# A change to a kernel

A Trainium2 kernel in Tile for eight cores. Each change is traced through the code before it is run; then its result is given, and at the end why.

## The inputs

From the reference program:

~~~python
kernel_name = 'mk_recurrent_d1_jaxref_r2_1e5ea2'
~~~

The reference program's inputs, by name, type and shape, before any split over the cores:

~~~text
L0_attn_x: bfloat16 [16, 1024, 512]
L0_attn_W_el: bfloat16 [512, 24]
L0_attn_b_el: bfloat16 [24]
L0_attn_W_le: bfloat16 [24, 512]
L0_attn_b_le: bfloat16 [512]
L0_ffn_router_w: bfloat16 [8, 512]
L0_ffn_expert_weights: bfloat16 [8, 512, 512]
~~~

## The kernel

This version passes the check below.

~~~python
import math
import numpy as np
import concourse.bass as bass
import concourse.tile as tile
from concourse import mybir
from concourse.replica_groups import logical_to_physical_core_id, get_dma_mask_from_physical
from concourse.libnrt import PhysicalAddress
BF = mybir.dt.bfloat16
F16 = mybir.dt.float16
F32 = mybir.dt.float32
I32 = mybir.dt.int32
U32 = mybir.dt.uint32
A = mybir.AluOpType
AF = mybir.ActivationFunctionType
X = mybir.AxisListType.X
_GOLAY_A = np.array([[1, 1, 1, 0, 1, 1, 1, 0, 0, 0, 1, 1], [1, 1, 0, 1, 1, 1, 0, 0, 0, 1, 1, 0], [1, 0, 1, 1, 1, 0, 0, 0, 1, 1, 0, 1], [0, 1, 1, 1, 0, 0, 0, 1, 1, 0, 1, 1], [0, 0, 0, 0, 1, 1, 1, 1, 1, 1, 1, 1], [1, 1, 1, 1, 0, 0, 0, 0, 0, 0, 0, 0], [0, 0, 0, 0, 1, 1, 1, 1, 0, 0, 0, 0], [1, 1, 0, 0, 1, 1, 0, 0, 1, 1, 0, 0], [1, 0, 1, 0, 1, 0, 1, 0, 1, 0, 1, 0], [0, 1, 0, 1, 0, 1, 0, 1, 0, 1, 0, 1], [1, 0, 0, 1, 1, 0, 0, 1, 1, 0, 0, 1], [0, 1, 1, 0, 0, 1, 1, 0, 0, 1, 1, 0]], dtype=np.float32)
N0 = 9
ND, T = 1, 16
NT = ND + T
U = 2 * T + 7
LEAD = 8
CHUNKS = [(0, 1), (1, 3), (3, 5), (5, 7), (7, 9), (9, 11), (11, 13), (13, 15), (15, 16), (16, 17)]
EARLY = 4
LANDED = (NT - CHUNKS[EARLY][0]) * 7 * 512
SHARED = 136 * 512
class Region:
    def __init__(self, tile_, start):
        self.tile_, self.top, self.rings = tile_, start, {}
    def tile(self, shape, dt, name, bufs=1):
        if name not in self.rings:
            n = 1
            for k in shape[1:]:
                n *= k
            n = n * (2 if dt in (F32, I32) else 1)
            self.rings[name] = [self.top, n, 0]
            self.top += (n + 31) // 32 * 32 * bufs
            assert self.top <= SHARED, (name, self.top)
        ring = self.rings[name]
        o = ring[0] + ring[2] % bufs * ((ring[1] + 31) // 32 * 32)
        ring[2] += 1
        ap = self.tile_[:, o:o + ring[1]]
        if dt != BF:
            ap = ap.bitcast(dt)
        if len(shape) == 2:
            return ap
        names = "abcd"[:len(shape) - 1]
        return ap.rearrange("p (" + " ".join(names) + ") -> p " + " ".join(names), **dict(zip(names, shape[1:])))
def input_shard_spec():
    return {}
def _tables():
    n = np.arange(512)
    basis = np.zeros((512, 512))
    f = np.zeros(512)
    row = 0
    for k in range(257):
        s = math.sqrt((1.0 if k in (0, 256) else 2.0) / 512)
        basis[row] = s * np.cos(2 * np.pi * ((n * k) % 512) / 512)
        f[row] = k / 512.0
        row += 1
        if 0 < k < 256:
            basis[row] = s * np.sin(2 * np.pi * ((n * k) % 512) / 512)
            f[row] = k / 512.0
            row += 1
    assert row == 512
    ka = (f.astype(np.float32) + np.float32(1e-8)).astype(np.float32)
    H = np.concatenate([_GOLAY_A.T, np.eye(12, dtype=np.float32)], axis=1)
    hb = np.zeros((128, 128))
    ob = np.zeros((128, 128))
    for j in range(4):
        hb[32 * j:32 * j + 24, 32 * j:32 * j + 12] = H.T
        ob[32 * j:32 * j + 12, 32 * j:32 * j + 12] = 1.0
    t16 = basis.reshape(4, 128, 512).transpose(1, 0, 2).reshape(128, 2048).astype(np.float16)
    lx = np.log(np.array([2.0, 4.0, 8.0, 16.0, 32.0], dtype=np.float32)).astype(np.float64)
    den = 5 * np.sum(lx * lx) - np.sum(lx) ** 2
    coef = -(5 * lx - np.sum(lx)) / den
    ka4 = ka.reshape(4, 128).T
    p = np.arange(128)
    tok = p[:, None] + 128 * np.arange(16)[None]
    rev8 = np.tile((8.0 - np.arange(8))[None], (128, 1))
    e = 8 * p[:, None] + np.arange(8)[None]
    msk = np.stack([(e < c) * 1.0 for c in (4, 16, 64, 256, 1024)], axis=1)
    mean = msk / np.array([4.0, 16.0, 64.0, 256.0, 1024.0])[None, :, None]
    rowm = ((p[:, None] // 64) == (p[None, :] // 64)) / 512.0
    t32 = np.concatenate([ka4, ka4 * ka4, np.tile(coef[None], (128, 1)), rev8, tok, msk.reshape(128, 40), mean.reshape(128, 40), rowm, np.ones((128, 128))], axis=1).astype(np.float32)
    trim = (p[:, None] < p[None, :]) * 1.0 - 1.0
    iota = np.tile(p[None], (128, 1))
    tb = np.concatenate([np.eye(128), hb, ob, trim, np.ones((128, 128)), iota, iota[:, :64] + 1, (p % 8)[:, None]], axis=1).astype(np.float32)
    return t16, t32, tb
def kernel(tc, ins, outs):
    nc = tc.nc
    v = nc.vector
    x_in = ins["L0_attn_x"][:, :, :].flatten_outer_dims()
    out = outs[0][:, :, :].flatten_outer_dims()
    w_el, b_el = ins["L0_attn_W_el"], ins["L0_attn_b_el"]
    w_le, b_le = ins["L0_attn_W_le"], ins["L0_attn_b_le"]
    w_r, w_e = ins["L0_ffn_router_w"], ins["L0_ffn_expert_weights"]
    t16, t32, tb = _tables()
    d16 = nc.inline_tensor(t16, name="tab16")
    d32 = nc.inline_tensor(t32, name="tab32")
    db = nc.inline_tensor(tb.astype(mybir.dt.np(BF)), name="tabb")
    xscr = nc.dram_tensor("xscr", [T * 128, 512], BF)
    yscr = nc.dram_tensor("yscr", [U * 128, 512], BF)
    early = [nc.dram_tensor(f"land{i}", [8, 128, (t1 - t0) * 512], BF) for i, (t0, t1) in enumerate(CHUNKS[:EARLY])]
    with (
        tc.sbuf_pool(name="one", bufs=1) as one,
        tc.psum_pool(name="pt", bufs=2) as pt,
        tc.psum_pool(name="p1", bufs=1) as p1,
        tc.psum_pool(name="pe", bufs=2) as pe,
        tc.psum_pool(name="ps", bufs=2) as ps,
    ):
        pid = nc.partition_id()
        xd = one.tile([128, 8], BF, name="xd")
        nc.scalar.dma_start(out=xd[:], in_=x_in[0:2, :].rearrange("r (q j) -> (r q) j", j=8))
        tab32 = one.tile([128, 373], F32, name="tab32")
        nc.scalar.dma_start(out=tab32[:], in_=d32[:, :])
        ka, ka2, coef, rev8, tokid = tab32[:, 0:4], tab32[:, 4:8], tab32[:, 8:13], tab32[:, 13:21], tab32[:, 21:37]
        msk, mean1 = (tab32[:, 37 + 40 * i:77 + 40 * i].rearrange("p (a b) -> p a b", b=8) for i in range(2))
        rowm, ones32 = tab32[:, 117:245], tab32[:, 245:373]
        tabb = one.tile([128, 833], BF, name="tabb")
        nc.scalar.dma_start(out=tabb[:], in_=db[:, :])
        ident, hb, ob, trim, ones = (tabb[:, 128 * i:128 * i + 128] for i in range(5))
        iota, iota1, ecol = tabb[:, 640:768], tabb[:, 768:832], tabb[:, 832:833]
        wr = one.tile([8, 512], BF, name="wr")
        nc.scalar.dma_start(out=wr[:], in_=w_r[:, :])
        AT = one.tile([128, 4, 512], F16, name="AT")
        gA = one.tile([128, 4, 512], F16, name="gA")
        PQ = one.tile([128, 2, 2, 256], F16, name="PQ")
        ww = one.tile([128, 3, 2, 24], F16, name="ww")
        wlf = one.tile([128, 4, 512], F16, name="wlf")
        CW = one.tile([128, 4, 32], F16, name="CW")
        W = one.tile([128, 8, 4, 512], BF, name="W")
        both = one.tile([128, SHARED], BF, name="both")
        wel = one.tile([128, 4, 24], BF, name="wel")
        wrT = one.tile([128, 4, 8], BF, name="wrT")
        wle = one.tile([128, 4, 512], BF, name="wle")
        belb = one.tile([128, 1], BF, name="belb")
        bel = one.tile([128, 1], F32, name="bel")
        def land(i, r):
            if i < EARLY:
                return early[i][r]
            t0, t1 = CHUNKS[i]
            o = ((t0 - CHUNKS[EARLY][0]) * 7 + (r - 1) * (t1 - t0)) * 512
            return both[:, o:o + (t1 - t0) * 512]
        def program(m):
            nt = NT if m else N0
            mem = Region(both, 0 if m else LANDED)
            def tl(shape, name, dt=F32):
                return mem.tile(shape, dt, f"{name}_{m}")
            xs, sv = (mem.tile([128, nt, 512], BF, k) for k in ("xs", "sv"))
            xT = mem.tile([128, 4, nt * 128], BF, "xT")
            if m:
                xv = x_in[bass.ds((pid + 6) % 7 * (NT * 128), NT * 128), :].rearrange("(p j) d -> p j d", p=128)
            else:
                xv = x_in[7 * NT * 128:7 * NT * 128 + N0 * 128, :].rearrange("(p j) d -> p j d", p=128)
            cuts = [0, 1, 5, 9, 13, 17] if m else [0, 3, 6, 9]
            groups = list(zip(cuts[:-1], cuts[1:]))
            for i, (t0, t1) in enumerate(groups):
                nc.sync.dma_start(out=xs[:, t0:t1, :], in_=xv[:, t0:t1, :])
            nc.sync.dma_start(out=AT[:], in_=d16[:, :].rearrange("p (c m) -> p c m", c=4))
            for e in range(8):
                nc.sync.dma_start(out=W[:, e], in_=w_e[e].rearrange("(c p) o -> p c o", p=128))
            nc.sync.dma_start(out=wel[:], in_=w_el[:, :].rearrange("(c p) o -> p c o", p=128))
            nc.gpsimd.memset(wle[:], 0.0)
            nc.gpsimd.memset(belb[:], 1.0)
            nc.gpsimd.memset(CW[:], 0.0)
            for j in range(4):
                nc.sync.dma_start(out=wle[32 * j:32 * j + 24, j, :], in_=w_le[:, :])
                nc.sync.dma_start(out=wle[32 * j + 24:32 * j + 25, j, :], in_=b_le[:].rearrange("(o d) -> o d", o=1))
                nc.sync.dma_start(out=belb[32 * j:32 * j + 24, :], in_=b_el[:].rearrange("(d o) -> d o", o=1))
            mhalf = tl([128, 1], "mhalf")
            nc.gpsimd.memset(mhalf[:], -0.5)
            def rstd(rs, var, power):
                nc.gpsimd.tensor_scalar(rs, var, 1e-5, None, op0=A.add)
                nc.gpsimd.tensor_tensor(rs, rs, power, op=A.pow)
            G = nc.gpsimd if m else v
            rs1, dc, sq, ss = tl([128, 1], "rsum"), tl([128, 8], "dc"), tl([128, 8], "sq"), tl([128, 1], "ss")
            v.tensor_reduce(rs1[:], xd[:], axis=X, op=A.add)
            pm = p1.tile([128, 16], F32, name="sm")
            nc.tensor.matmul(pm[:, 0:1], lhsT=rowm, rhs=rs1[:], start=True, stop=True)
            v.tensor_scalar(dc[:], xd[:], pm[:, 0:1], None, op0=A.subtract)
            v.scalar_tensor_tensor(sq[:], dc[:], 1.0, dc[:], op0=A.mult, op1=A.mult, accum_out=ss[:])
            nc.tensor.matmul(pm[:, 1:2], lhsT=rowm, rhs=ss[:], start=True, stop=True)
            rd = tl([128, 1, 1], "rd")
            v.tensor_copy(ss[:], pm[:, 1:2])
            rstd(rd[:, 0, :], ss[:], mhalf[:])
            G.tensor_scalar(dc[:], dc[:], rd[:, 0, :], None, op0=A.mult)
            m5, c5, g5, cnt = tl([128, 5, 8], "m5"), tl([128, 5], "c5"), tl([128, 5, 8], "g5"), tl([128, 5], "cnt")
            dcb = dc[:].unsqueeze(1).to_broadcast([128, 5, 8])
            G.tensor_tensor(m5[:], dcb, mean1, op=A.mult)
            v.tensor_reduce(c5[:], m5[:], axis=X, op=A.add)
            nc.tensor.matmul(pm[:, 2:7], lhsT=ones32, rhs=c5[:], start=True, stop=True)
            v.tensor_tensor(g5[:], dcb, pm[:, 2:7].unsqueeze(2).to_broadcast([128, 5, 8]), op=A.is_gt)
            G.tensor_tensor(g5[:], g5[:], msk, op=A.mult)
            v.tensor_reduce(c5[:], g5[:], axis=X, op=A.add)
            nc.tensor.matmul(pm[:, 8:13], lhsT=ones32, rhs=c5[:], start=True, stop=True)
            v.tensor_scalar_max(cnt[:], pm[:, 8:13], 1.0)
            order, fence = [], {}
            def filter_rows():
                nc.scalar.activation(cnt[:], cnt[:], AF.Ln)
                G.tensor_tensor(cnt[:], cnt[:], coef, op=A.mult)
                D, od, aa, bb = (tl([128, 1], k) for k in ("D", "od", "aa", "bb"))
                v.tensor_reduce(D[:], cnt[:], axis=X, op=A.add)
                G.tensor_scalar(D[:], D[:], 1.0, 2.0, op0=A.max, op1=A.min)
                G.tensor_scalar(od[:], D[:], 0.2, 1.0, op0=A.mult, op1=A.add)
                G.tensor_tensor(od[:], od[:], D[:], op=A.mult)
                G.tensor_scalar(aa[:], D[:], 0.5, 1.0, op0=A.mult, op1=A.add)
                G.tensor_scalar_mul(bb[:], D[:], 0.1)
                th, gk = tl([128, 2, 4], "th"), tl([128, 4], "gk")
                G.tensor_scalar(th[:, 0, :], ka, aa[:], od[:], op0=A.mult, op1=A.add)
                G.tensor_scalar(th[:, 0, :], th[:, 0, :], -1.0, math.pi, op0=A.mult, op1=A.add)
                G.tensor_scalar(th[:, 1, :], ka2, bb[:], od[:], op0=A.mult, op1=A.add)
                G.tensor_tensor(th[:, 1, :], th[:, 1, :], ka, op=A.subtract)
                G.tensor_scalar(th[:, 1, :], th[:, 1, :], -1.0, math.pi / 2, op0=A.mult, op1=A.add)
                sin = nc.scalar.activation(th[:], th[:], AF.Sin)
                order.append(sin.ins)
                G.tensor_tensor(gk[:], th[:, 0, :], th[:, 1, :], op=A.mult)
                for c in range(4):
                    nc.scalar.activation(gA[:, c, :], AT[:, c, :], AF.Copy, scale=gk[:, c:c + 1])
            def build_c():
                nc.gpsimd.tensor_tensor(wlf[:, :, 0:256], wle[:, :, 0:256], wle[:, :, 256:512], op=A.add)
                nc.gpsimd.tensor_tensor(wlf[:, :, 256:512], wle[:, :, 0:256], wle[:, :, 256:512], op=A.subtract)
                nc.gpsimd.tensor_tensor(ww[:, 0], wel[:, 0:2, :], wel[:, 2:4, :], op=A.add)
                nc.gpsimd.tensor_tensor(ww[:, 1], wel[:, 0:2, :], wel[:, 2:4, :], op=A.subtract)
                nc.gpsimd.tensor_tensor(ww[:, 2], wel[:, 2:4, :], wel[:, 0:2, :], op=A.subtract)
                for mc in range(2):
                    pc = ps.tile([128, 512], F32, name="ps")
                    for c in range(4):
                        nc.tensor.matmul(pc[:], lhsT=AT[:, c, mc * 128:(mc + 1) * 128], rhs=gA[:, c, :], start=c == 0, stop=c == 3)
                    half = mem.tile([128, 512], F32, "half")
                    nc.scalar.activation(half, pc[:], AF.Copy, scale=0.5)
                    v.tensor_tensor(PQ[:, 0, mc, :], half[:, 0:256], half[:, 256:512], op=A.add)
                    v.tensor_tensor(PQ[:, 1, mc, :], half[:, 0:256], half[:, 256:512], op=A.subtract)
                pcw = p1.tile([128, 4, 24], F32, name="sm")
                for mc in range(4):
                    o = mc % 2 * 128
                    for q in range(2):
                        for c in range(2):
                            nc.tensor.matmul(pcw[:, mc, :], lhsT=PQ[:, q, c, o:o + 128], rhs=ww[:, q * (1 + mc // 2), c, :], start=q + c == 0, stop=q + c == 2)
                v.tensor_copy(CW[:, :, 0:24], pcw[:])
            pw = pt.tile([128, 4, 8], BF, name="tp")
            for c in range(4):
                nc.tensor.transpose(pw[:, c, :], wr[:, c * 128:(c + 1) * 128], ident[0:8, 0:8])
            v.tensor_copy(wrT[:], pw[:])
            def tsl(t):
                return slice(t * 128, (t + 1) * 128)
            pls = {}
            sts = {}
            def stats(g):
                t0, t1 = groups[g]
                n = t1 - t0
                st, mv, rs = (mem.tile([128, n, k], F32, f"{nm}{m}{n}", 2) for nm, k in (("st", 6), ("mv", 2), ("rs", 1)))
                for j in range(n):
                    v.bn_stats(st[:, j, :], xs[:, t0 + j, :])
                    v.bn_aggr(mv[:, j, :], st[:, j, :])
                    yield
                rstd(rs[:], mv[:, :, 1:2], mhalf[:].unsqueeze(1).to_broadcast([128, n, 1]))
                sts[g] = (mv, rs)
            def ln(g, other=()):
                t0, t1 = groups[g]
                n = t1 - t0
                mv, rs = sts[g]
                other = iter(other)
                xn = mem.tile([128, n, 512], BF, f"xn{m}{n}", 3 if n > 3 else 2)
                key = ("sp" if g and m else g)
                if key not in pls:
                    pls[key] = p1.tile([128, T if key == "sp" else n, 8], F32, name="pl")
                pl, off = pls[key], (ND if key == "sp" else t0)
                for j in range(n):
                    t = t0 + j
                    next(other, None)
                    v.tensor_scalar(xn[:, j, :], xs[:, t, :], mv[:, j, 0:1], rs[:, j, :], op0=A.subtract, op1=A.mult)
                    tp = pt.tile([128, 4, 128], BF, name="tp")
                    for c in range(4):
                        nc.tensor.transpose(tp[:, c, :], xn[:, j, c * 128:(c + 1) * 128], ident)
                    nc.scalar.copy(xT[:, :, tsl(t)], tp[:])
                    for c in range(4):
                        logit = nc.tensor.matmul(pl[:, t - off, :], lhsT=xT[:, c, tsl(t)], rhs=wrT[:, c, :], start=c == 0, stop=c == 3)
                fence["ln"] = logit.ins
                for _ in other:
                    pass
                if key == "sp":
                    nc.scalar.dma_start(out=xscr[(t0 - ND) * 128:(t1 - ND) * 128, :].rearrange("(j p) d -> p j d", p=128), in_=xn[:])
            def top2(pl, n, tag):
                def t_(shape, name, dt=F32):
                    return tl(shape, name + tag, dt)
                def bc(ap):
                    return ap.unsqueeze(2).to_broadcast([128, n, 8])
                mx, d = t_([128, n], "mx"), t_([128, n, 8], "d")
                v.tensor_reduce(mx[:], pl[:], axis=X, op=A.max)
                v.tensor_tensor(d[:], pl[:], bc(mx[:]), op=A.subtract)
                ky, km = t_([128, n, 8], "ky"), t_([128, n], "km")
                OH = t_([128, 2, n, 8], "OH", BF)
                rv = rev8.unsqueeze(1).to_broadcast([128, n, 8])
                v.scalar_tensor_tensor(ky[:], d[:], 0.0, rv, op0=A.is_equal, op1=A.mult)
                v.tensor_reduce(km[:], ky[:], axis=X, op=A.max)
                v.tensor_tensor(OH[:, 0], ky[:], bc(km[:]), op=A.is_equal)
                d2, m2, kz, kn = t_([128, n, 8], "dd"), t_([128, n], "m2"), t_([128, n, 8], "kz"), t_([128, n], "kn")
                v.scalar_tensor_tensor(d2[:], OH[:, 0], -3e38, d[:], op0=A.mult, op1=A.add)
                v.tensor_reduce(m2[:], d2[:], axis=X, op=A.max)
                v.tensor_tensor(kz[:], d2[:], bc(m2[:]), op=A.is_equal)
                v.tensor_tensor(kz[:], kz[:], rv, op=A.mult)
                v.tensor_reduce(kn[:], kz[:], axis=X, op=A.max)
                v.tensor_tensor(OH[:, 1], kz[:], bc(kn[:]), op=A.is_equal)
                def weights():
                    ex, sm, p0, r1 = t_([128, n, 8], "ex"), t_([128, n], "sm"), t_([128, n], "p0"), t_([128, n], "r1")
                    nc.scalar.activation(ex[:], d[:], AF.Exp)
                    nc.scalar.activation(r1[:], m2[:], AF.Exp)
                    v.tensor_reduce(sm[:], ex[:], axis=X, op=A.add)
                    v.reciprocal(p0[:], sm[:])
                    p1v, tot, w0, bi = t_([128, n], "p1v"), t_([128, n], "tot"), t_([128, n], "w0"), t_([128, n], "bi")
                    v.tensor_tensor(p1v[:], p0[:], r1[:], op=A.mult)
                    v.scalar_tensor_tensor(tot[:], p0[:], 1e-6, p1v[:], op0=A.add, op1=A.add)
                    v.reciprocal(tot[:], tot[:])
                    v.tensor_tensor(w0[:], p0[:], tot[:], op=A.mult)
                    v.tensor_tensor(bi[:], p1v[:], r1[:], op=A.mult)
                    v.tensor_tensor(bi[:], bi[:], p0[:], op=A.add)
                    v.tensor_tensor(bi[:], bi[:], w0[:], op=A.mult)
                    return w0, r1, bi
                return OH, weights
            dw = {}
            def dense_weights(t0, n, key):
                OH, weights = top2(pls[key], n, f"g{key}")
                w0, r1, bi = weights()
                w1, wt = tl([128, n], f"w1g{key}"), tl([128, n, 8], f"wtg{key}")
                tmp = tl([128, n, 8], f"wug{key}")
                v.tensor_tensor(w1[:], w0[:], r1[:], op=A.mult)
                v.tensor_tensor(wt[:], OH[:, 0], w0[:].unsqueeze(2).to_broadcast([128, n, 8]), op=A.mult)
                v.tensor_tensor(tmp[:], OH[:, 1], w1[:].unsqueeze(2).to_broadcast([128, n, 8]), op=A.mult)
                v.tensor_tensor(wt[:], wt[:], tmp[:], op=A.add)
                for j in range(n):
                    dw[t0 + j] = (wt[:, j, :], bi[:, j:j + 1])
            rt = {}
            def route():
                OH, weights = top2(pls["sp"], T, "sp")
                def flat(t):
                    return t[:].rearrange("p a b -> p (a b)")
                ntok = tl([128, 16], "ntok")
                nc.gpsimd.tensor_scalar(ntok[:], tokid, -1.0, None, op0=A.mult)
                reset, onev = tl([128, 8, T], "reset", BF), tl([128, 8 * T], "onev", BF)
                nc.gpsimd.memset(reset[:], 1.0)
                nc.gpsimd.memset(reset[:, :, 0:1], 0.0)
                nc.gpsimd.memset(onev[:], 1.0)
                mk, ce = tl([128, 8, T], "mk", BF), tl([128, 8, T], "ce", BF)
                v.tensor_tensor(mk[:].rearrange("p e t -> p t e"), OH[:, 0], OH[:, 1], op=A.add)
                v.tensor_tensor_scan(flat(ce), flat(reset), flat(mk), 0.0, op0=A.mult, op1=A.add)
                pr = p1.tile([128, 2, 8, T], F32, name="sm")
                pr0, pr1 = (pr[:, i].rearrange("p e t -> p (e t)") for i in range(2))
                nc.tensor.matmul(pr0, lhsT=ones, rhs=flat(ce), start=True, stop=True)
                nc.tensor.matmul(pr1, lhsT=trim, rhs=flat(mk), start=True, stop=False)
                nc.tensor.matmul(pr1, lhsT=ones, rhs=flat(ce), start=False, stop=True)
                tI, OI = tl([128, 8, T], "tI", I32), tl([128, 8, T + 1], "OI", I32)
                nc.gpsimd.memset(OI[:, :, 0:1], 0)
                v.tensor_single_scalar(tI[:], pr[:, 0], 127.0, op=A.add)
                v.tensor_single_scalar(OI[:, :, 1:T + 1], tI[:], 7, op=A.arith_shift_right)
                dO, inc, z = tl([128, T, 8], "dO"), tl([128, T, 8], "inc"), tl([128, T, 8], "z")
                v.tensor_tensor(dO[:].rearrange("p t e -> p e t"), OI[:, :, 1:T + 1], OI[:, :, 0:T], op=A.subtract)
                v.tensor_tensor_scan(flat(inc), onev[:], flat(dO), 0.0, op0=A.mult, op1=A.add)
                zs, cur = tl([128, 8, T], "zs"), tl([128, 8, T], "cur")
                nc.gpsimd.memset(zs[:, :, 0:1], 0.0)
                v.tensor_tensor(zs[:, :, 1:T].rearrange("p e t -> p t e"), dO[:, 0:T - 1, :], inc[:, 0:T - 1, :], op=A.mult)
                v.tensor_tensor_scan(flat(cur), flat(reset), flat(zs), 0.0, op0=A.mult, op1=A.max)
                D1, ng, be = tl([128, 8, T], "D1"), tl([128, 8, T], "ng"), tl([128, 8, T], "be")
                v.scalar_tensor_tensor(D1[:], OI[:, :, 0:T], -128.0, pr[:, 1], op0=A.mult, op1=A.add)
                v.tensor_single_scalar(ng[:], D1[:], 0.0, op=A.is_lt)
                v.scalar_tensor_tensor(be[:], ng[:], 128.0, D1[:], op0=A.mult, op1=A.add)
                def pick(S, src, dst):
                    v.tensor_tensor(S[:], OH[:], src[:].rearrange("p e t -> p t e").unsqueeze(1).to_broadcast([128, 2, T, 8]), op=A.mult)
                    v.tensor_reduce(dst[:], S[:].rearrange("p k t e -> p (k t) e"), axis=X, op=A.add)
                S, bf, af = tl([128, 2, T, 8], "S"), tl([128, 2 * T], "bf"), tl([128, 2 * T], "af")
                pick(S, be, bf)
                gi_, ae = tl([128, 8, T], "gi_"), tl([128, 8, T], "ae")
                v.tensor_tensor(gi_[:].rearrange("p e t -> p t e"), inc[:], dO[:], op=A.subtract)
                v.scalar_tensor_tensor(D1[:], D1[:], 0.0, gi_[:], op0=A.is_ge, op1=A.mult)
                v.scalar_tensor_tensor(ae[:], cur[:], -1.0, ng[:], op0=A.add, op1=A.mult)
                v.tensor_tensor(ae[:], ae[:], D1[:], op=A.add)
                Sa = tl([128, 2, T, 8], "Sa")
                pick(Sa, ae, af)
                Ao = tl([128, 2 * T, U], "Ao", F16)
                v.tensor_tensor(Ao[:], iota[:, 0:U].unsqueeze(1).to_broadcast([128, 2 * T, U]), af[:].unsqueeze(2).to_broadcast([128, 2 * T, U]), op=A.is_equal)
                nbf = tl([128, 2 * T], "nbf")
                v.tensor_scalar_mul(nbf[:], bf[:], -1.0)
                pidx = p1.tile([128, U], F32, name="sm")
                for i in range(2 * T):
                    Bo = mem.tile([128, 128], F16, "Bo", 14)
                    if i % 5 == 4:
                        nc.scalar.activation(Bo[:], iota, AF.Abs, bias=nbf[:, i:i + 1])
                        nc.scalar.activation(Bo[:], Bo[:], AF.Relu, bias=tokid[:, i % T:i % T + 1], scale=ntok[:, i % T:i % T + 1])
                    else:
                        v.tensor_scalar(Bo[:], iota, bf[:, i:i + 1], tokid[:, i % T:i % T + 1], op0=A.is_equal, op1=A.mult)
                    mm = nc.tensor.matmul(pidx[:], lhsT=Bo[:], rhs=Ao[:, i, :], start=i == 0, stop=i == 2 * T - 1)
                fence["route"] = mm.ins
                gi = tl([128, U], "gi", I32)
                last = v.tensor_copy(gi[:], pidx[:])
                zz, zc = tl([128, 8 * T], "zz"), tl([128, 1], "zc")
                v.tensor_tensor(z[:], dO[:], inc[:], op=A.mult)
                v.tensor_tensor(zz[:], flat(z), ident[:, 0:8 * T], op=A.mult)
                v.tensor_reduce(zc[:], zz[:], axis=X, op=A.add)
                ou = tl([128, U], "ou", BF)
                v.tensor_scalar(ou[:], iota1[:, 0:U], zc[:], None, op0=A.is_equal)
                pu = p1.tile([1, U], F32, name="pl")
                nc.tensor.matmul(pu[:], lhsT=ecol, rhs=ou[:], start=True, stop=True)
                ei = one.tile([1, U], I32, name="ei")
                v.tensor_copy(ei[:], pu[:])
                sI = tl([128, 2 * T], "sI", I32)
                v.scalar_tensor_tensor(sI[:], af[:], 128.0, bf[:], op0=A.mult, op1=A.add)
                fence["gi"] = last.ins
                with tc.issue_after(last.ins):
                    w0, r1, bi = weights()
                rt.update(gi=gi, ei=ei, sI=sI, w0=w0, r1=r1, bi=bi)
            cors = {}
            def golay(t0, ng, k):
                n, R = k * 128, 32 * ng
                pb = ps.tile([128, 512], F32, name="ps")
                for g in range(ng):
                    for c in range(4):
                        o = (t0 + g * k) * 128
                        nc.tensor.matmul(pb[32 * g:32 * g + 32, 0:n], lhsT=CW[:, c, :], rhs=xT[:, c, o:o + n], start=c == 0, stop=c == 3, tile_position=(0, 32 * g), skip_group_check=True)
                bits, syn, cor = (tl([128, n], f"{q}{t0}", BF) for q in ("bits", "syn", "cor"))
                v.tensor_scalar(bits[0:R], pb[0:R, 0:n], bel[0:R], 0.0, op0=A.add, op1=A.is_gt)
                pb = ps.tile([128, 512], F32, name="ps")
                nc.tensor.matmul(pb[0:R, 0:n], lhsT=hb[0:R, 0:R], rhs=bits[0:R], start=True, stop=True)
                v.tensor_single_scalar(syn[0:R], pb[0:R, 0:n], 0.5, op=A.is_gt)
                pb = ps.tile([128, 512], F32, name="ps")
                nc.tensor.matmul(pb[0:R, 0:n], lhsT=ob[0:R, 0:R], rhs=syn[0:R], start=True, stop=True)
                v.scalar_tensor_tensor(syn[0:R], pb[0:R, 0:n], 3.5, syn[0:R], op0=A.is_le, op1=A.mult)
                v.tensor_tensor(cor[0:R], bits[0:R], syn[0:R], op=A.not_equal)
                v.tensor_scalar_mul(cor[0:R], cor[0:R], 0.5)
                for i in range(ng * k):
                    cors[t0 + i] = (cor, i // k, i % k, R)
            uvs = {}
            def fold(t):
                uv = uvs[t] = mem.tile([128, 2, 2, 128], F16, "uv", 3)
                for q, op in ((0, A.add), (1, A.subtract)):
                    v.tensor_tensor(uv[:, q], xT[:, 0:2, tsl(t)], xT[:, 2:4, tsl(t)], op=op)
            def filt(t):
                cor, g, j, R = cors[t]
                uv = uvs.pop(t)
                p = ps.tile([128, 512], F32, name="ps")
                for q in range(2):
                    o = p[:, 256 * q:256 * q + 256]
                    for c in range(2):
                        nc.tensor.matmul(o, lhsT=uv[:, q, c, :], rhs=PQ[:, q, c, :], start=c == 0, stop=False)
                    nc.tensor.matmul(o, lhsT=cor[0:R, tsl(j)], rhs=wlf[0:R, g, 256 * q:256 * q + 256], start=False, stop=True)
                sd = mem.tile([128, 512], F16, "sd", 2)
                nc.scalar.copy(sd, p[:])
                v.tensor_tensor(sv[:, t, 0:256], sd[:, 0:256], sd[:, 256:512], op=A.add)
                v.tensor_tensor(sv[:, t, 256:512], sd[:, 0:256], sd[:, 256:512], op=A.subtract)
            def finish(t, arg, bias, scale):
                gg = mem.tile([128, 512], BF, "gg", 3)
                nc.scalar.activation(gg[:], arg, AF.Silu, bias=bias, scale=scale)
                v.tensor_tensor(gg[:], gg[:], sv[:, t, :], op=A.mult)
                v.tensor_tensor(xs[:, t, :], xs[:, t, :], gg[:], op=A.add)
            accs = {}
            def dense_part(t, e):
                wt, bi = dw[t]
                if e == 0:
                    accs[t] = tl([128, 512], f"acc{t}", BF) if m else mem.tile([128, 512], F32, "acc", 2)
                acc = accs[t]
                p = pe.tile([128, 512], F32, name="pe")
                for c in range(4):
                    nc.tensor.matmul(p[:], lhsT=xT[:, c, tsl(t)], rhs=W[:, e, c, :], start=c == 0, stop=c == 3)
                if m:
                    y = acc if e == 0 else mem.tile([128, 512], BF, "yd", 3)
                    nc.scalar.activation(y[:], p[:], AF.Copy, scale=wt[:, e:e + 1])
                    if e:
                        nc.gpsimd.tensor_tensor(acc[:], acc[:], y[:], op=A.add)
                elif e == 0:
                    v.tensor_scalar(acc[:], p[:], wt[:, e:e + 1], None, op0=A.mult)
                else:
                    v.scalar_tensor_tensor(acc[:], p[:], wt[:, e:e + 1], acc[:], op0=A.mult, op1=A.add)
            def dense(t):
                for e in range(8):
                    dense_part(t, e)
            if m == 0:
                for _ in stats(0):
                    pass
                for i, (t0, t1) in enumerate(groups):
                    ln(i, stats(i + 1) if i + 1 < len(groups) else ())
                    if i == 0:
                        filter_rows()
                    dense_weights(t0, t1 - t0, i)
                build_c()
                v.tensor_copy(bel[:], belb[:])
                golay(0, 3, 3)
                for i in range(len(CHUNKS)):
                    cc.wait_inc(cc.sems[i], 3 * 16 + 4 * 8, acquire=[early[i][:, :, :]] if i < EARLY else [land(i, r) for r in range(1, 8)])
                ov = out[0:7 * NT * 128, :].rearrange("(r p j) d -> r p j d", r=7, p=128)
                o0 = out[7 * NT * 128:, :].rearrange("(p j) d -> p j d", p=128)
                for t in range(nt):
                    fold(t)
                    dense(t)
                    filt(t)
                    finish(t, accs[t][:], dw[t][1], 1.0)
                    nc.gpsimd.dma_start(out=o0[:, t, :], in_=xs[:, t, :])
                for i, (t0, t1) in enumerate(CHUNKS):
                    for r in range(1, 8):
                        nc.sync.dma_start(out=ov[r - 1, :, t0:t1, :], in_=land(i, r).rearrange("p (j d) -> p j d", d=512))
                return
            xgt, xgT, ys = {}, {}, {}
            xgs = [mem.tile([128, 512], BF, "xg", 8) for _ in range(8)]
            for _ in range(3):
                wide = mem.tile([128, 4, 512], BF, f"xn{m}4", 3)
                xgs += [wide[:, j, :] for j in range(4)]
            def unit_gather(u):
                xg = xgs[u % len(xgs)]
                nc.gpsimd.indirect_dma_start(out=xg[:], out_offset=None, in_=xscr[:, :], in_offset=bass.IndirectOffsetOnAxis(ap=rt["gi"][:, u:u + 1].bitcast(U32), axis=0))
                xgt[u] = xg
            def unit_T(u):
                tp = pt.tile([128, 4, 128], BF, name="tp")
                xg = xgt.pop(u)
                for c in range(4):
                    nc.tensor.transpose(tp[:, c, :], xg[:, c * 128:(c + 1) * 128], ident)
                xt = mem.tile([128, 4, 128], BF, "xgT", 4)
                (v.tensor_copy if u % 2 else nc.scalar.copy)(xt[:], tp[:])
                xgT[u] = xt
            def unit_M(u):
                xt = xgT.pop(u)
                ev = nc.tensor.value_load(rt["ei"][0:1, u:u + 1], min_val=0, max_val=7)
                p = pe.tile([128, 512], F32, name="pe")
                for c in range(4):
                    nc.tensor.matmul(p[:], lhsT=xt[:, c, :], rhs=W[:, bass.ds(ev, 1), c, :].rearrange("p a o -> p (a o)"), start=c == 0, stop=c == 3)
                y = mem.tile([128, 512], BF, "y", 3)
                nc.scalar.copy(y[:], p[:])
                nc.sync.dma_start(out=yscr[u * 128:(u + 1) * 128, :], in_=y[:])
            def need(t):
                return min(U, 2 * (t - ND) + 9)
            def y_gather(t):
                ys[t] = []
                for k in range(2):
                    y = mem.tile([128, 512], BF, f"y{k}", 6)
                    i = k * T + t - ND
                    nc.gpsimd.indirect_dma_start(out=y[:], out_offset=None, in_=yscr[0:need(t) * 128, :], in_offset=bass.IndirectOffsetOnAxis(ap=rt["sI"][:, i:i + 1].bitcast(U32), axis=0))
                    ys[t].append(y)
            def combine(t):
                y0, y1 = ys.pop(t)
                i = t - ND
                v.scalar_tensor_tensor(y0[:], y1[:], rt["r1"][:, i:i + 1], y0[:], op0=A.mult, op1=A.add)
                finish(t, y0[:], rt["bi"][:, i:i + 1], rt["w0"][:, i:i + 1])
            def send(i):
                t0, t1 = CHUNKS[i]
                for arm in tc.SwitchCoreId([mybir.EngineType.Pool], n=128):
                    rank = arm.logical % 8
                    q0 = logical_to_physical_core_id(arm.logical - rank)
                    pa0 = PhysicalAddress.from_phys(q0)
                    mask = get_dma_mask_from_physical(arm.pa.phys, q0)
                    if rank != 0:
                        done = cc.sems[len(CHUNKS)]
                        cc.remote_dma(land(i, rank), xs[:, t0:t1, :].rearrange("p j d -> p (j d)"), remote_sem=cc.sems[i], pid=pa0.pnc, routing_id=pa0.rid, dma_engine_mask=mask, local_sem=done)
                        if i == len(CHUNKS) - 1:
                            cc.wait_inc(done, len(CHUNKS) * bin(mask).count("1"), acquire_for_writing=[xs], block_collective=True)
                    else:
                        cc.wait_entry_barrier(synchronizes=[])
            todo = {}
            def at(u, f, *a):
                todo.setdefault(u, []).append((f, a))
            for _ in stats(0):
                pass
            ln(0, stats(1))
            for i in range(1, len(groups)):
                ln(i, stats(i + 1) if i + 1 < len(groups) else ())
            route()
            with tc.issue_after(fence["ln"]):
                dense_weights(0, ND, 0)
                dense(0)
                filter_rows()
            with tc.issue_after(fence["gi"]):
                build_c()
            with tc.issue_after(fence["ln"]):
                for t in range(1, ND):
                    dense(t)
            with tc.issue_after(fence["gi"]):
                v.tensor_copy(bel[:], belb[:])
                golay(0, 4, 2)
                golay(8, 3, 3)
                for t in range(4):
                    fold(t)
                    filt(t)
            for u in range(LEAD, U):
                at((u - LEAD) // 2 if u < 28 else 11 + 2 * (u - 28), unit_gather, u)
            for t in range(4, NT):
                at(2 * t + 2, fold, t)
                at(2 * t + 4, filt, t)
            for t in range(ND):
                at(t, lambda t=t: finish(t, accs[t][:], dw[t][1], 1.0))
            when, last = {t: t - 10 for t in range(ND)}, 0
            for t in range(ND, NT):
                last = max(need(t) + 1, last + 1)
                when[t] = last
                at(last, y_gather, t)
                at(last + 5, combine, t)
            for i, (t0, t1) in enumerate(CHUNKS):
                at(max(8, when[t1 - 1] + 7), send, i)
            ET = mybir.EngineType
            lead = 0
            with tc.manual_schedule(engines={ET.PE, ET.Activation, ET.DVE, ET.Pool}):
                for u in range(LEAD):
                    unit_gather(u)
                for u in range(U + 30):
                    while lead < min(U, u + (2 if u < 4 else 3)):
                        unit_T(lead)
                        lead += 1
                    if u < U:
                        unit_M(u)
                    for f, a in todo.get(u, []):
                        f(*a)
        with tc.collective(replica_groups=[list(range(8))], shared_outs=[l[:, :, :] for l in early] + [both[:]], sems=len(CHUNKS) + 1) as cc:
            with tc.If(pid == 0) as c0:
                cc.wait_entry_barrier(synchronizes=[])
                program(0)
            with c0.Else():
                program(1)
~~~

## The check

Each version is built for the chip and then run in the instruction-level simulator with its race detector on. The run must end, and the outputs must be finite and agree with the reference within bounds. A version can fail by a data race, a semaphore race, a deadlock, NaN or inf, wrong values, a read of memory that it has not written, or a refusal by the build. The simulator fills memory that was never written with NaN and refuses most reads of bytes that still belong to an earlier tile. Tile gives a tile its slot at its first write; tiles of one tag take their slots in the order in which the code first writes them, while other ready work may be reordered; a deadlock over slots is found when the kernel is built.

## Change 1, to the kernel above

~~~diff
--- before.py
+++ after.py
@@ -441,15 +441,24 @@
                     for c in range(2):
                         nc.tensor.matmul(o, lhsT=uv[:, q, c, :], rhs=PQ[:, q, c, :], start=c == 0, stop=False)
                     nc.tensor.matmul(o, lhsT=cor[0:R, tsl(j)], rhs=wlf[0:R, g, 256 * q:256 * q + 256], start=False, stop=True)
-                sd = mem.tile([128, 512], F16, "sd", 2)
+                sd = sds[t] = mem.tile([128, 512], F16, "sd", 2)
                 nc.scalar.copy(sd, p[:])
+            sds = {}
+            def unfold(t):
+                sd = sds.pop(t)
                 v.tensor_tensor(sv[:, t, 0:256], sd[:, 0:256], sd[:, 256:512], op=A.add)
                 v.tensor_tensor(sv[:, t, 256:512], sd[:, 0:256], sd[:, 256:512], op=A.subtract)
-            def finish(t, arg, bias, scale):
-                gg = mem.tile([128, 512], BF, "gg", 3)
+            ggs = {}
+            def gate(t, arg, bias, scale):
+                gg = ggs[t] = mem.tile([128, 512], BF, "gg", 3)
                 nc.scalar.activation(gg[:], arg, AF.Silu, bias=bias, scale=scale)
+            def close(t):
+                gg = ggs.pop(t)
                 v.tensor_tensor(gg[:], gg[:], sv[:, t, :], op=A.mult)
                 v.tensor_tensor(xs[:, t, :], xs[:, t, :], gg[:], op=A.add)
+            def finish(t, *a):
+                gate(t, *a)
+                close(t)
             accs = {}
             def dense_part(t, e):
                 wt, bi = dw[t]
@@ -490,6 +499,7 @@
                     fold(t)
                     dense(t)
                     filt(t)
+                    unfold(t)
                     finish(t, accs[t][:], dw[t][1], 1.0)
                     nc.gpsimd.dma_start(out=o0[:, t, :], in_=xs[:, t, :])
                 for i, (t0, t1) in enumerate(CHUNKS):
@@ -535,7 +545,11 @@
                 y0, y1 = ys.pop(t)
                 i = t - ND
                 v.scalar_tensor_tensor(y0[:], y1[:], rt["r1"][:, i:i + 1], y0[:], op0=A.mult, op1=A.add)
-                finish(t, y0[:], rt["bi"][:, i:i + 1], rt["w0"][:, i:i + 1])
+                y0s[t] = y0
+            y0s = {}
+            def combine_gate(t):
+                i = t - ND
+                gate(t, y0s.pop(t)[:], rt["bi"][:, i:i + 1], rt["w0"][:, i:i + 1])
             def send(i):
                 t0, t1 = CHUNKS[i]
                 for arm in tc.SwitchCoreId([mybir.EngineType.Pool], n=128):
@@ -575,11 +589,13 @@
                 for t in range(4):
                     fold(t)
                     filt(t)
+                    unfold(t)
             for u in range(LEAD, U):
                 at((u - LEAD) // 2 if u < 28 else 11 + 2 * (u - 28), unit_gather, u)
             for t in range(4, NT):
                 at(2 * t + 2, fold, t)
                 at(2 * t + 4, filt, t)
+                at(2 * t + 5, unfold, t)
             for t in range(ND):
                 at(t, lambda t=t: finish(t, accs[t][:], dw[t][1], 1.0))
             when, last = {t: t - 10 for t in range(ND)}, 0
@@ -588,8 +604,10 @@
                 when[t] = last
                 at(last, y_gather, t)
                 at(last + 5, combine, t)
+                at(last + 6, combine_gate, t)
+                at(last + 7, close, t)
             for i, (t0, t1) in enumerate(CHUNKS):
-                at(max(8, when[t1 - 1] + 7), send, i)
+                at(max(8, when[t1 - 1] + 8), send, i)
             ET = mybir.EngineType
             lead = 0
             with tc.manual_schedule(engines={ET.PE, ET.Activation, ET.DVE, ET.Pool}):
~~~

### Trace

**Step 1. The diff in order.**
- Hunk 1: `filt` stores its `sd` slice in `sds[t]`, and the two `sv` writes move to `unfold(t)`. `finish` splits into `gate` (Silu into `gg`) and `close` (multiply by `sv`, add into `xs`). Rings `sd` (2) and `gg` (3) are touched.
- Hunk 2: in core 0's loop, `unfold(t)` is called between `filt(t)` and `finish`.
- Hunk 3: `combine` leaves `y0` in `y0s[t]`; `combine_gate` runs the Silu from it. Rings `y0`, `y1` (6 each) are touched.
- Hunk 4: `unfold(t)` in the setup loop for t = 0..3, and `at(2 * t + 5, unfold, t)` for t = 4..16.
- Hunk 5: `combine_gate` at `last + 6`, `close` at `last + 7`, `send` one trip later.

**Step 2. What kind of memory the rings are.** `Region.tile` returns slices of the one tile `both`: `o = ring[0] + ring[2] % bufs * (...)`. A ring slot is therefore only an address range. Reusing it before the last read in code order raises no slot wait; the later read would simply take the newer data. Each lengthened lifetime needs checking in code order.

**Step 3. The trip numbers.** U = 39, ND = 1. `need(t) = min(39, 2(t-1)+9)`.
- For t = 1, need is 9, so last = max(10, 1) = 10.
- For t = 2, need is 11, so last = 12.
- For t = 9, need is 25, so last = 26.
- For t = 15, need is 37, so last = 38.
- For t = 16, need is 39, so last = 40.

So `when[t] = 2t + 8`. Then y_gather is at 2t+8, combine at 2t+13, combine_gate at 2t+14 and close at 2t+15. For t = 16 these are 40, 45, 46 and 47. The loop is `range(U + 30)`, trips 0 to 68, so none is dropped.

**Step 4. Can the `sd` slot be overwritten before `unfold` reads it?** In setup, `fold(t)`, `filt(t)` and `unfold(t)` run in one iteration, so the next `filt` comes after. In the main loop:
- filt(4) at 12, unfold(4) at 13, filt(5) at 14, unfold(5) at 15.
- filt(10) at 24, unfold(10) at 25, filt(11) at 26.
- filt(16) at 36, unfold(16) at 37.

At most one `sd` is outstanding, with two slots. Setup ends with unfold(3) before trip 0. The lifetime fits.

**Step 5. Is `sv[:, t]` written before `close(t)` reads it?** unfold(t) is at 2t+5 for t ≥ 4 and close(t) at 2t+15, so ten trips separate them: 13 against 23 for t = 4, 37 against 47 for t = 16. For t = 1..3 the write is in setup and close is at 17, 19 and 21. For t = 0, `finish` runs at trip 0, after `unfold(0)` in setup. Both halves, 0:256 and 256:512, are written. No column is left unwritten.

**Step 6. `gg`, three slots.** finish(0) at trip 0 takes slot 0 and closes it there. gate(1) is at 16 with close(1) at 17; gate(2) at 18, close(2) at 19; gate(3) at 20 takes slot 0 again, long closed. The last pair is gate(16) at 46 and close(16) at 47. Only one `gg` is open at a time, and `ggs.pop(t)` finds the key its gate stored one trip earlier.

**Step 7. `y0`, six slots, now read one trip later.** y_gather(t) fills at 2t+8, combine updates in place at 2t+13, and the Silu reads at 2t+14. The same slot is refilled by y_gather(t+6) at 2t+20. For t = 1: read at 16, refilled by t = 7 at 22. For t = 10: read at 34, refilled by t = 16 at 40. Six trips remain. `y1` is last read in combine, as its line `v.scalar_tensor_tensor(y0[:], y1[:], ...)` shows.

**Step 8. Does every send follow its close?** `send` is at `max(8, when[t1 - 1] + 8)`.
- Chunk 0 has t1-1 = 0 and when[0] = -10, so send is at 8; finish(0) was at trip 0.
- Chunk (1, 3): t = 2, close at 19, send at 20; close(1) was at 17.
- Chunk (9, 11): t = 10, close at 35, send at 36.
- Chunk (15, 16): t = 15, close at 45, send at 46.
- Chunk (16, 17): close at 47, send at 48.

Had send stayed at +7 it would share a trip with close; the moved constant puts it a full trip later. The `xs` read thus stands after the write in code order, and Tile derives the wait from that. After trip 48 nothing writes `xs`, so `acquire_for_writing=[xs]` meets no later writer here. The order of sends stays 0..9, so the final `wait_inc(done, len(CHUNKS) * ...)` still follows all ten remote DMAs.

**Step 9. Semaphore counts.** No `remote_dma` or `wait_inc` is added or removed. Core 0 still waits for `3 * 16 + 4 * 8` per chunk, and each nonzero rank still sends each chunk once. The amounts are untouched.

**Step 10. Could the manual order of PE, Activation, DVE and Pool form a cycle?** Every dependency runs from an earlier traced instruction to a later one, and the four queues follow that same order. On Activation, gate(t) at 2t+14 waits for DVE's combine at 2t+13. On DVE, close at 2t+15 waits for that gate, and unfold waits for a copy one trip back. Pool's send waits for DVE's close. None of them waits on something traced later. PSUM tag `ps` is freed by `nc.scalar.copy(sd, p[:])`, still in `filt`, so `unfold` holds no bank; first-write order of `ps`, `pe` and `tp` is unchanged.

**Step 11. Same-trip neighbours.** At odd u = 23, the list holds unfold(9), combine(5) and close(4): `sv` row 9, `y0` slot of 5, `sv` and `xs` row 4. At even u = 24: fold(11), filt(10), y_gather(8), combine_gate(5) and the send for t = 4. Disjoint data. Same-engine read-after-write on DVE inside `close`, where `gg` is written and then read, is an unchanged pair of instructions; the Trainium skill's Vector page warns that the automatic DRAIN after every DVE op does not make it safe, and the semaphores come from Tile's tracking of `both`, in which the `gg` ranges lie.

**Step 12. Names and legality.** `sds`, `ggs` and `y0s` are assigned in the body of `program` before any call; `y0s = {}` follows `combine`'s definition but precedes the schedule loop. Core 0 returns before `y0s`, and uses only `sds` and `ggs`, both defined earlier. In core 0, filt, unfold, finish gives the same instruction sequence as the old body. Operands, dtypes and engines are the same as before. No ring name or depth is added, so the region's total is the same.

**Step 13. Weighing.** No fault was found. The riskiest new access is the later Silu read of `y0` on Activation; it is closed by the six-deep `y{k}` ring with `at(last + 6, combine_gate, t)` against a refill at 2t+20. The next is the `xs` read in `send`, closed by `when[t1 - 1] + 8`. The forecast is that the version passes.

Verdict before the run: it passes the check (chance of passing: 95 in 100).

### Result

The version passed the check.

## Why change 1 passed

A near version read memory that it had not written, or went out of bounds:

~~~text
concourse.bass_interp.WorkerFailure: Worker process crashed during simulation: 1 (exit code 1)
Worker 1 raised RuntimeError: Attempt to read data for sbuf tensor both_131 (id: 17) accessed memory that's uninitialized
~~~

From that version to this one:

~~~diff
--- before.py
+++ after.py
@@ -500,4 +500,5 @@
                     dense(t)
                     filt(t)
+                    unfold(t)
                     finish(t, accs[t][:], dw[t][1], 1.0)
                     nc.gpsimd.dma_start(out=o0[:, t, :], in_=xs[:, t, :])
~~~

The easiest place to break was the data path through `sv`. The change takes the two writes of `sv[:, t, ...]` out of `filt` and puts them in `unfold`, which runs only where it is called. `program` serves both arms, so three callers need it: core 0's `for t in range(nt)` loop, the setup loop, and `at(2 * t + 5, unfold, t)`. Here all three have it.

On core 0 the order is `filt(t)`, `unfold(t)`, `finish(t, accs[t][:], dw[t][1], 1.0)`, so `close` multiplies `gg` by a row just written.

The near version lacks exactly core 0's `unfold(t)`. In `program(0)` nothing else writes `sv`, which lies in `both` above `LANDED` = 35840: after `xs` (9 × 512 = 4608), it spans 40448 to 45056, beyond the landing area. The message reports a read of uninitialized bytes of `both_131`. It names no instruction, but the only line that reads `sv` is the multiply in `close`, `v.tensor_tensor(gg[:], gg[:], sv[:, t, :], op=A.mult)`. The map from worker 1 to core 0 is not printed, but only that arm differs.

The rule, a read needs an earlier write of those bytes, comes from the check and the message. On cores 1 to 7 the later trips hold too: `unfold` one trip later at 2t+5 for t from 4, `close` two trips later at 2t+15 for t from 1, `send` after it.

The trace in hindsight. The outcome was reached by the right reasons. Step 12 decided it for core 0: "filt, unfold, finish gives the same instruction sequence as the old body". Step 5 did so for the other arm, where ten trips part 2t+5 from 2t+15 for t from 4. Recounted and confirmed: `when[t] = 2t + 8`, the `y0` refill at 2t+20 against the read at 2t+14, and sends at 8, 20, 36, 46 and 48. One step is incomplete: step 11 gives the list at u = 23 as three entries, but `unit_gather(34)` falls there too, since 11 + 2 * (34 - 28) = 23. It fills `xgs[14]`, a slice of the `xn` ring that the other three do not touch, so the verdict stands. The final weighing named the `y0` read as riskiest, while the near version broke on `sv`; steps 5 and 12 had closed that. The pass settles the simulator's view of the ring lifetimes and send order, not the chip. No step rested on unseen lines.

To carry over. When a write is moved out of a helper into a new function that each caller must call, list every caller of the old helper in both arms and check that the new call precedes the first read there.
